# A change to a kernel

A Trainium2 kernel in raw Bass. Each change is traced through the code before it is run; then its result is given, and at the end why.

## The inputs

From the reference program:

~~~python
kernel_name = 'mk_xattn_seq_d2_seqx_r4_d86a6b'
~~~

The reference program's inputs, by name, type and shape:

~~~text
x: float32 [16, 512, 256]
ctx_1024: float32 [16, 64, 256]
itok_BxS_0_255: int32 [16, 512]
L0_xattn_gamma_q: float32 [256]
L0_xattn_gamma_kv: float32 [256]
L0_xattn_Wq: float32 [256, 256]
L0_xattn_Wk: float32 [256, 256]
L0_xattn_Wv: float32 [256, 256]
L0_xattn_Wo: float32 [256, 256]
L1_xattn_Wq: float32 [256, 256]
L1_xattn_bq: float32 [256]
L1_xattn_Wk: float32 [256, 256]
L1_xattn_bk: float32 [256]
L1_xattn_Wv: float32 [256, 256]
L1_xattn_bv: float32 [256]
L1_xattn_Wf: float32 [256, 256]
L1_xattn_bf: float32 [256]
L1_xattn_ln_gamma: float32 [256]
L1_xattn_ln_beta: float32 [256]
~~~

## The kernel

This version passes the check below. Parts that the changes do not touch are left out, as marked.

~~~python
import concourse.bass as bass
from concourse import mybir
from contextlib import ExitStack
B, T, D, K, H = 16, 512, 256, 64, 16
HD = D // H
P = 128
DC = D // P
TT = T // P
SHIFTS = 3
HPH = H // DC
EPS_RMS = 1.1920929e-07
EPS_DEN = 1e-06
LN_EPS = 1e-05
CT = B * K // P
RING = 3
C_ID, C_SEL, C_POS, C_EPS, C_END = 0, 128, 224, 225, 226
CENTRE, UP, DOWN = range(SHIFTS)
def xattn_pair(nc: bass.Bass, xT, ctx, ctxT, idx, vectors, wq0T, wk0T, wv0T, wo0T,
               wq1, wk1, wv1, wf1, bf1, ln_g, ln_b, consts, out):
    f32 = mybir.dt.float32
    f32r = mybir.dt.float32r
    i32 = mybir.dt.int32
    ALU = mybir.AluOpType
    ACT = mybir.ActivationFunctionType
    AX = mybir.AxisListType
    es = ExitStack()
    with es:
        def sb(name, shape, dt=f32):
            return es.enter_context(nc.sbuf_tensor(name, shape, dt))
        def sem(name):
            return es.enter_context(nc.semaphore(name))
        cst = sb("cst", [P, C_END])
        ident = cst[:, C_ID:C_ID + P]
# ... lines 34 to 36 left out
        vec = sb("vec", [P, 5, DC])
        bf_row = sb("bf_row", [P, D])
        lng_row = sb("lng_row", [P, D])
        lnb_row = sb("lnb_row", [P, D])
        minus_half = sb("minus_half", [P, CT])
        x_ring = sb("x_ring", [P, RING, DC, T])
# ... lines 43 to 45 left out
        vfd = sb("vfd", [P, B, D])
        k1T = sb("k1T", [P, DC, B * K])
# ... lines 48 to 61 left out
        att = qkp[:, SHIFTS:SHIFTS + 2, :].rearrange("p s (j d) -> p s j d", j=TT)
# ... lines 63 to 67 left out
        o_hi = sb("o_hi", [P, DC, T], f32r)
        o_lo = sb("o_lo", [P, DC, T], f32r)
        xp_hi = sb("xp_hi", [P, DC, T], f32r)
        xp_lo = sb("xp_lo", [P, DC, T], f32r)
        scT = sb("scT", [P, 2 * P])
        nmax = sb("nmax", [P, TT])
        ssum = sb("ssum", [P, TT])
        rsum = sb("rsum", [P, TT])
        enf = sb("enf", [P, TT, K])
        eT = sb("eT", [P, 2, P])
        stats = sb("stats", [P, TT, 6])
        mean_gap, mean2, nmean2, m2_sum, m2_part, gap_sq, var4, half_rstd = (sb(n, [P, TT]) for n in (
            "mean_gap", "mean2", "nmean2", "m2_sum", "m2_part", "gap_sq", "var4", "half_rstd"))
        rstd = sb("rstd", [P, TT])
        nbias = sb("nbias", [P, TT])
        bufs = sb("bufs", [P, 8, DC * T])
        xsq, q0, xpT, q1T = (bufs[:, n, :].rearrange("p (c t) -> p c t", c=DC) for n in (0, 3, 4, 5))
        zn, zo = (bufs[:, n, :].rearrange("p (j d) -> p j d", j=TT) for n in (6, 7))
        def rows(t):
            return t.rearrange("p a b -> p (a b)").rearrange("p (t d) -> p t d", d=D)
# ... lines 88 to 99 left out
        ps = es.enter_context(nc.psum_tensor("ps", [P, 8, 512], f32))
# ... lines 101 to 103 left out
        sc_rows = ps[:, 4, 2 * P:4 * P].rearrange("p (j n) -> p j n", n=K)
        ex = ps[:, 4, 0:2 * P].rearrange("p (j n) -> p j n", n=K)
        vec_in, cst_in, wk1_in, wkv_in, wq0_in, wv1_in, wf1_in, w1_in, ln_in, x_in, idx_in = map(sem, (
            "vec_in", "cst_in", "wk1_in", "wkv_in", "wq0_in", "wv1_in", "wf1_in", "w1_in", "ln_in", "x_in", "idx_in"))
# ... lines 108 to 119 left out
        den_ready, dcl_ready, rden_ready, wn_ready, vg_mm, att_ready, sum_ready, o_mm, oh_ready, ol_ready = map(sem, (
            "den_ready", "dcl_ready", "rden_ready", "wn_ready", "vg_mm", "att_ready", "sum_ready", "o_mm", "oh_ready", "ol_ready"))
        xp_mm, xp_ready, xph_ready, xpl_ready, q1_mm, q1_ready, scT_mm, scT_cp, sc_mm = map(sem, (
            "xp_mm", "xp_ready", "xph_ready", "xpl_ready", "q1_mm", "q1_ready", "scT_mm", "scT_cp", "sc_mm"))
        nmax_ready, ex_ready, rsum_ready, enf_ready = map(sem, (
            "nmax_ready", "ex_ready", "rsum_ready", "enf_ready"))
        eT_mm, eT_ready, z_mm = map(sem, ("eT_mm", "eT_ready", "z_mm"))
        stats_ready, parts_ready, gap_ready, mean_ready, var_ready, rstd_ready, nbias_ready = map(sem, (
            "stats_ready", "parts_ready", "gap_ready", "mean_ready", "var_ready", "rstd_ready", "nbias_ready"))
        kvs_zero = [sem(f"kvs_zero_{r}") for r in range(2)]
        kvs_in = [sem(f"kvs_in_{r}") for r in range(2)]
        zn_ready, zg_ready, zo_ready, out_done, last_zg, last_zo, last_out_done = map(sem, (
            "zn_ready", "zg_ready", "zo_ready", "out_done", "last_zg", "last_zo", "last_out_done"))
        def out_rows(j, at=0, cols=D):
            at += (j % 2) * D
            return ps[:, 6 + j // 2, at:at + cols]
        def tile_pair(t, u):
            return t[:, 2 * u:2 * u + 2, :].rearrange("p h k -> p (h k)")
        block = es.enter_context(nc.Block())
        def steps(step):
            for s in range(1, B + 4):
                e, a, f, b, n = (i if 0 <= i < B else None for i in (s, s - 1, s - 2, s - 3, s - 4))
                step(e, a, f, b, n)
        def f32_view(t):
            return t.bitcast(f32)
        K1_BANKS = (2, 3, 5, 4)
        KV_BANKS = (6, 7, 4, 0)
        V1_BANKS = (4, 5, 2, 3)
        VF_BANKS = (4, 5, 4, 5)
        Q0_BANKS = (1, 5)
        TURN_BANKS = (3, 2)
        O0_BANKS = (3, 2)
        Q1_BANKS = (4, 5)
        crossing = [kv_cross[:, 0, :, :], kv_cross[:, 1, :, :], w_hi["o0"][:, :, :], w_lo["o0"][:, :, :],
                    w_hi["q1"][:, :, :], w_lo["q1"][:, :, :], kv_cross[:, 0, :, :], kv_cross[:, 1, :, :]]
        @block.sync
        def _(sp):
            def weight(dst, src, done):
                sp.dma_start(dst, src.rearrange("(c p) e -> p c e", p=P)).then_inc(done, 16)
            def context_columns(n):
                cols = slice(n * 512, (n + 1) * 512)
                sp.dma_start(ctxT_sb[:, :, cols], ctxT[:, cols].rearrange("(c p) n -> p c n", p=P)).then_inc(ctxT_in[n], 16)
            def context_rows(n):
                sp.dma_start(ctx_sb[:, 4 * n:4 * n + 4, :],
                             ctx[n * 512:(n + 1) * 512, :].rearrange("(t p) d -> p t d", p=P)).then_inc(ctx_in[n], 16)
            def load(i):
                sp.dma_start(x_ring[:, i % RING, :, :], xT[i].rearrange("(c p) t -> p c t", p=P)).then_inc(x_in, 16)
                sp.dma_start(idx_ring[:, i % RING, :], idx[i].partition_broadcast(P)).then_inc(idx_in, 16)
            def cross(t):
                sp.wait_ge(kv_hi_done, 2 * t + 2)
                sp.wait_ge(kv_lo_done, 2 * t + 2)
                sp.dma_start(f32_view(kv0[K:P, 2 * t, :, :]), f32_view(crossing[t][0:K, :, :])).then_inc(kv_in[t], 16)
                sp.dma_start(f32_view(kv0[0:K, 2 * t + 1, :, :]), f32_view(crossing[t][K:P, :, :])).then_inc(kv_in[t], 16)
            def shifted(i):
                r = i % 2
                sp.wait_ge(kvs_zero[r], 1)
                sp.wait_ge(kv_in[i // 2], 32)
                if i > 1:
                    sp.wait_ge(kvs_in[r], 64 * (i // 2))
                    sp.wait_ge(vg_mm, 3 * (i - 2) + 2)
                for lo in (0, K):
                    sp.dma_start(f32_view(kvs[r][lo:lo + K - 1, 0, :, :]), f32_view(kv0[lo + 1:lo + K, i, :, :])).then_inc(kvs_in[r], 16)
                    sp.dma_start(f32_view(kvs[r][lo + 1:lo + K, 1, :, :]), f32_view(kv0[lo:lo + K - 1, i, :, :])).then_inc(kvs_in[r], 16)
            def final_rows(group):
                sp.wait_ge(vf_copied, 2 * group + 2)
                for half in range(2):
                    for odd in range(2):
                        sp.dma_start(vfd[half * K:(half + 1) * K, 8 * group + odd:8 * group + 8:2, :],
                                     vfn[odd * K:(odd + 1) * K, 4 * group:4 * group + 4, :]).then_inc(vfd_in, 16)
# ... lines 189 to 217 left out
            for t, v in ((lng_row, ln_g), (lnb_row, ln_b)):
                sp.dma_start(t[:, :], v.partition_broadcast(P)).then_inc(ln_in, 16)
            def step(e, a, f, b, n):
                if e is not None and e >= RING:
                    if e == RING:
                        final_rows(0)
                        final_rows(1)
                    sp.wait_ge(xp_ready, 2 * (e - RING) + 2)
                    sp.wait_ge(onehot_ready, e - RING + 1)
                    sp.wait_ge(x_in, 16 * e)
                    sp.wait_ge(idx_in, 16 * e)
                    load(e)
                if e is not None and e >= 2:
                    shifted(e)
            steps(step)
            for h in range(2):
                sp.wait_ge(last_zo, h + 1)
                sp.dma_start(out[B - 1, 2 * h * P:(2 * h + 2) * P, :].rearrange("(j p) d -> p j d", p=P),
                             zo[:, 2 * h:2 * h + 2, :]).then_inc(last_out_done, 16)
            sp.wait_ge(last_out_done, 16 * 2)
        @block.gpsimd
        def _(pool):
            G = nc.gpsimd
            G.memset(minus_half[:, :], -0.5).then_inc(half_set, 1)
            def clear_shifted(r):
                G.tensor_scalar(kvs[r][:, :, :, :].rearrange("p a m d -> p (a m d)"), minus_half[:, 0:1].broadcast_to([P, 4 * D]),
                                0.5, None, ALU.add).then_inc(kvs_zero[r], 1)
            pool.wait_ge(half_set, 1)
            clear_shifted(0)
            def context_scale(n):
                tiles = slice(4 * n, 4 * n + 4)
                pool.wait_ge(cms_done, 4 * n + 4)
                G.tensor_scalar(cmean[:, tiles], cms[:, tiles], 1.0 / D, EPS_RMS, ALU.mult, ALU.add).then_inc(cmean_done, 1)
                pool.wait_ge(cmean_done, n + 1)
                pool.wait_ge(half_set, 1)
                G.tensor_tensor(crs[:, tiles], cmean[:, tiles], minus_half[:, tiles], ALU.pow).then_inc(crs_done, 1)
            def split_x_lo(e):
                pool.wait_ge(xh_ready, 2 * e + 2)
                G.tensor_tensor(x_lo[:, :, :], x_ring[:, e % RING, :, :], f32_view(x_hi[:, :, :]), ALU.subtract).then_inc(xl_ready, 2)
            context_scale(0)
            split_x_lo(0)
            context_scale(1)
            pool.wait_ge(kv_mm, CT)
            clear_shifted(1)
            def step(e, a, f, b, n):
                if n is not None:
                    pool.wait_ge(stats_ready, n + 1)
                    mean_e, m2_e, mean_o, m2_o = (stats[:, :, i] for i in (1, 2, 4, 5))
                    G.tensor_tensor(mean_gap[:, :], mean_e, mean_o, ALU.subtract).then_inc(gap_ready, 1)
                    G.tensor_tensor(m2_sum[:, :], m2_e, m2_o, ALU.add).then_inc(parts_ready, 1)
                    pool.wait_ge(gap_ready, 2 * n + 1)
                    G.tensor_tensor(gap_sq[:, :], mean_gap[:, :], mean_gap[:, :], ALU.mult).then_inc(gap_ready, 1)
                    pool.wait_ge(parts_ready, n + 1)
                    G.tensor_scalar(m2_part[:, :], m2_sum[:, :], 4.0 / D, 4.0 * LN_EPS, ALU.mult, ALU.add).then_inc(var_ready, 1)
                    G.tensor_tensor(mean2[:, :], mean_e, mean_o, ALU.add).then_inc(mean_ready, 1)
                    pool.wait_ge(gap_ready, 2 * n + 2)
                    pool.wait_ge(var_ready, 2 * n + 1)
                    G.tensor_tensor(var4[:, :], m2_part[:, :], gap_sq[:, :], ALU.add).then_inc(var_ready, 1)
                    pool.wait_ge(mean_ready, 2 * n + 1)
                    G.tensor_scalar(nmean2[:, :], mean2[:, :], -1.0, None, ALU.mult).then_inc(mean_ready, 1)
                    pool.wait_ge(var_ready, 2 * n + 2)
                    G.tensor_tensor(half_rstd[:, :], var4[:, :], minus_half[:, 0:TT], ALU.pow).then_inc(rstd_ready, 1)
                    pool.wait_ge(rstd_ready, n + 1)
                    pool.wait_ge(mean_ready, 2 * n + 2)
                    G.tensor_tensor(rstd[:, :], half_rstd[:, :], half_rstd[:, :], ALU.add).then_inc(nbias_ready, 1)
                    G.tensor_tensor(nbias[:, :], nmean2[:, :], half_rstd[:, :], ALU.mult).then_inc(nbias_ready, 1)
                if n is not None and n < B - 1:
                    pool.wait_ge(zn_ready, 2 * n + 2)
                    if n == 0:
                        pool.wait_ge(ln_in, 16 * 2)
                    else:
                        pool.wait_ge(out_done, 16 * n)
                    G.tensor_tensor(zo, zn, lng_row[:, :].unsqueeze(1).broadcast_to([P, TT, D]), ALU.mult).then_inc(zg_ready, 1)
                    pool.wait_ge(zg_ready, n + 1)
                    G.tensor_tensor(zo, zo, lnb_row[:, :].unsqueeze(1).broadcast_to([P, TT, D]), ALU.add).then_inc(zo_ready, 1)
                if e is not None:
                    split_x_lo(e)
                if n is not None and n < B - 1:
                    pool.wait_ge(zo_ready, n + 1)
                    pool.dma_start(out[n].rearrange("(j p) d -> p j d", p=P), zo).then_inc(out_done, 16)
            steps(step)
            pool.wait_ge(out_done, 16 * (B - 1))
        @block.tensor
        def _(pe):
            mm = nc.tensor.matmul
            def keys1(n, e):
                i = 2 * n + e
                for c in range(DC):
                    last = mm(ps[:, K1_BANKS[i], :], raw["k1"][:, c, e * P:(e + 1) * P], ctxT_sb[:, c, n * 512:(n + 1) * 512],
                              start=(c == 0), stop=(c == DC - 1))
                last.then_inc(k1_mm, 1)
            def product(o, hi, lo, m_hi, m_lo, start, stop, done=None):
                mm(o, hi, m_hi, start=start, stop=False)
                mm(o, lo, m_hi, start=False, stop=False)
                last = mm(o, hi, m_lo, start=False, stop=stop)
                if stop and done is not None:
                    last.then_inc(done, 1)
                return last
            def keys_values0(t):
                n, cols = t // 4, slice((t % 4) * P, (t % 4 + 1) * P)
                if t < 2:
                    for c in range(DC):
                        last = mm(ps[:, KV_BANKS[t], :].rearrange("p (m d) -> p m d", m=2), ctxT_sb[:, c, cols], wkv[:, :, c, :],
                                  start=(c == 0), stop=(c == DC - 1))
                    last.then_inc(kv_mm, 1)
                    return
                if t >= 4:
# ... lines 325 to 329 left out
            def values1(n, e):
                cols = slice(e * P, (e + 1) * P)
                for c in range(DC):
                    product(ps[:, V1_BANKS[2 * n + e], :], v1_hi[:, c, cols], v1_lo[:, c, cols], ct_hi[n][:, c, :], ct_lo[n][:, c, :],
                            c == 0, c == DC - 1, v1_mm)
            def final_values(pair):
                for t in (2 * pair, 2 * pair + 1):
                    for c in range(DC):
                        last = mm(ps[:, VF_BANKS[pair], (t % 2) * D:(t % 2 + 1) * D], v1T[:, c, t * P:(t + 1) * P], wf_raw[:, c, :],
                                  start=(c == 0), stop=(c == DC - 1))
                last.then_inc(vf_mm, 1)
            def weight(name, c, e):
                return (t[name][:, c, e * P:(e + 1) * P] for t in (w_hi, w_lo))
            def shift_rows(i, s, m):
                return kv0[:, i, m, :] if s == CENTRE else kvs[i % 2][:, s - UP, m, :]
            def picked_keys(a, s, bank0):
                for g in range(DC):
                    i = mm(ps[:, bank0 + g, :], shift_rows(a, s, 0)[:, g * P:(g + 1) * P], onehot[:, a % 2, :], start=True, stop=True)
                i.then_inc(kg_mm, 1)
            def picked_values(f, s, bank0):
                for j in range(TT):
                    i = mm(ps[:, bank0 + j // 2, (j % 2) * D:(j % 2 + 1) * D], onehot[:, f % 2, j * P:(j + 1) * P],
                           shift_rows(f, s, 1),
                           start=True, stop=True)
                i.then_inc(vg_mm, 1)
            def centre_keys(a):
                pe.wait_ge(onehot_ready, a + 1)
                pe.wait_ge(kv_in[a // 2], 32)
                picked_keys(a, CENTRE, 2)
            def up_keys(a):
                pe.wait_ge(kvs_in[a % 2], 64 * (a // 2 + 1))
                picked_keys(a, UP, 6)
            def queries0(a, e):
                for c in range(DC):
                    product(ps[:, Q0_BANKS[e], :], *weight("q0", c, e), x_hi[:, c, :], x_lo[:, c, :], c == 0, c == DC - 1, q0_mm)
            def head_sums(a):
                pe.wait_ge(qk_ready, 3 * a + 3)
                pe.wait_ge(xsq_ready, a + 1)
                for g in range(DC):
                    for s in range(SHIFTS + 1):
                        i = mm(ps[32 * s:32 * s + 32, 0, :], sum_sel[:, g if s < SHIFTS else 2, :],
                               qk[:, s, g, :] if s < SHIFTS else xsq[:, g, :], start=(g == 0), stop=(g == DC - 1))
                i.then_inc(s_mm, 1)
# ... lines 373 to 408 left out
            def step(e, a, f, b, n):
# ... lines 410 to 479 left out
                def queries1(i):
                    for c in range(DC):
                        product(ps[:, Q1_BANKS[i], :], *weight("q1", c, i), xp_hi[:, c, :], xp_lo[:, c, :], c == 0, c == DC - 1, q1_mm)
# ... lines 483 to 486 left out
                if a is not None:
                    if n is not None:
                        pe.wait_ge(zn_ready, 2 * n + 2)
                    up_keys(a)
                if a is not None:
# ... lines 492 to 497 left out
                if a is not None:
                    pe.wait_ge(sum_ready, 2 * f + 1)
                    picked_keys(a, DOWN, 0)
                if f is not None:
# ... lines 502 to 508 left out
                if b is not None:
# ... lines 510 to 517 left out
                    else:
                        pe.wait_ge(zn_ready, 2 * n + 2)
                    for j in range(TT):
                        for c in range(DC):
                            mm(out_rows(j, c * P, P), xpT[:, c, j * P:(j + 1) * P], ident,
                               is_transpose=True, start=(j % 2 == 0 and c == 0), stop=False, skip_group_check=True)
                    pe.wait_ge(scT_cp, b + 1)
                    for u in range(2):
                        i = nc.tensor.transpose(ps[:, 4, (2 + u) * P:(3 + u) * P], scT[:, u * P:(u + 1) * P], ident)
                    i.then_inc(sc_mm, 1)
                if a is not None:
                    head_sums(a)
            for s in range(2, B + 4):
                e, a, f, b, n = (i if 0 <= i < B else None for i in (s, s - 1, s - 2, s - 3, s - 4))
                step(e, a, f, b, n)
        @block.scalar
        def _(act):
            A = nc.scalar.activation
            act.dma_start(raw["k1"], wk1.rearrange("(c p) e -> p c e", p=P)).then_inc(wk1_in, 16)
            act.dma_start(vec[:, :, :], vectors).then_inc(vec_in, 16)
            act.dma_start(raw["v0"], wv0T.rearrange("(c p) e -> p c e", p=P)).then_inc(wkv_in, 16)
            act.dma_start(raw["q0"], wq0T.rearrange("(c p) e -> p c e", p=P)).then_inc(wq0_in, 16)
            act.wait_ge(half_set, 1)
            A(warm[:, :], minus_half[:, 0:1], ACT.Gelu)
            def split_context(n):
                act.wait_ge(ctxT_in[n], 16)
                A(ct_hi[n][:, :, :], ctxT_sb[:, :, n * 512:(n + 1) * 512], ACT.Copy).then_inc(ct_hi_ready, 1)
            def context_squares(n):
                act.wait_ge(ctx_in[n], 16)
                for t in range(4 * n, 4 * n + 4):
                    if t:
                        act.wait_ge(cms_done, t)
                    A(scT[:, :], ctx_sb[:, t, :], ACT.Square, accum_out=cms[:, t:t + 1]).then_inc(cms_done, 1)
            def copy_keys1(n, e):
                act.wait_ge(k1_mm, 2 * n + e + 1)
                if n == 0 and e == 0:
                    act.wait_ge(vec_in, 16)
                A(k1T[:, e, n * 512:(n + 1) * 512], ps[:, K1_BANKS[2 * n + e], :], ACT.Gelu,
                  bias=vec[:, 3, e:e + 1]).then_inc(k1_copied, 1)
            def copy_values1(n, e):
                act.wait_ge(v1_mm, 2 * n + e + 1)
                A(v1T[:, e, n * 512:(n + 1) * 512], ps[:, V1_BANKS[2 * n + e], :], ACT.Gelu,
                  bias=vec[:, 4, e:e + 1]).then_inc(v1_copied, 1)
            def round_keys_values(t):
                act.wait_ge(kv_mm, t + 1)
                act.wait_ge(crs_done, t // 4 + 1)
                if t >= 6:
                    act.wait_ge(kv_in[t - 6], 32)
                for odd, dst in ((0, kv0[0:K, 2 * t, :, :]), (1, crossing[t][K:P, :, :])):
                    half = slice(odd * K, (odd + 1) * K)
                    A(dst.rearrange("p m d -> p (m d)"), ps[half, KV_BANKS[t % 4], :], ACT.Identity,
                      bias=0.0, scale=crs[half, t:t + 1]).then_inc(kv_hi_done, 1)
            def split_x_hi(e):
                act.wait_ge(x_in, 16 * e + 16)
                if e > 0:
                    act.wait_ge(q0_mm, 2 * e)
                A(x_hi[:, :, :], x_ring[:, e % RING, :, :], ACT.Copy).then_inc(xh_ready, 2)
            def copy_q0(a, g):
                act.wait_ge(q0_mm, 2 * a + g + 1)
                A(q0[:, g, :], ps[:, Q0_BANKS[g], :], ACT.Copy).then_inc(q0_cp, 1)
            def square_x(a):
                if a > 0:
                    act.wait_ge(s_mm, a)
                A(xsq, x_ring[:, a % RING, :, :], ACT.Square).then_inc(xsq_ready, 1)
# ... lines 582 to 599 left out
            def step(e, a, f, b, n):
                def normalise(tiles):
                    act.wait_ge(nbias_ready, 2 * n + 2)
                    if n > 0:
                        act.wait_ge(zg_ready, n)
                    for j in tiles:
                        i = A(zn[:, j, :], out_rows(j), ACT.Identity,
                              bias=nbias[:, j:j + 1], scale=rstd[:, j:j + 1])
                    i.then_inc(zn_ready, 1)
                if n is not None:
                    act.wait_ge(nmax_ready, n + 1)
                    for j in range(TT):
                        A(ex[:, j, :], sc_rows[:, j, :], ACT.Exp, bias=nmax[:, j:j + 1],
                          accum_out=ssum[:, j:j + 1]).then_inc(ex_ready, 1)
                if f is not None:
                    act.wait_ge(s_mm, f + 1)
                    A(s_sb[:, :], ps[:, 0, :], ACT.Relu, bias=den_eps).then_inc(s_cp, 1)
                if b is not None:
                    for g in range(DC):
                        act.wait_ge(o_mm, 2 * b + g + 1)
                        A(o_hi[:, g, :], ps[:, TURN_BANKS[g], :], ACT.Copy).then_inc(oh_ready, 1)
                if f is not None:
                    act.wait_ge(sT_mm, f + 1)
                    by_row = w.rearrange("p s j h -> p j s h")
                    A(by_row, by_row, ACT.Square).then_inc(w_ready, 1)
                if n is not None:
                    act.wait_ge(eT_mm, n + 1)
                    A(eT[:, :, :].rearrange("p a t -> p (a t)"), ps[:, 4, 2 * P:4 * P], ACT.Copy).then_inc(eT_ready, 1)
                if a is not None and f is not None:
                    copy_q0(a, 0)
                    if f == 0:
                        for i in range(DC):
                            copy_values1(0, i)
                    square_x(a)
                if b is not None:
                    for g in (1, 0):
                        act.wait_ge(xp_ready, 2 * b + (2 - g))
                        A(xp_hi[:, g, :], xpT[:, g, :], ACT.Copy).then_inc(xph_ready, 1)
                if n is not None:
                    normalise(range(2, TT))
                if a is not None and f is not None:
                    if f == 0:
                        for i in range(DC):
                            copy_values1(1, i)
                    copy_q0(a, 1)
                if n is not None:
                    normalise(range(0, 2))
                if b is not None:
                    for i in range(DC):
                        act.wait_ge(q1_mm, 2 * b + i + 1)
                        last = A(q1T[:, i, :], ps[:, Q1_BANKS[i], :], ACT.Gelu, bias=vec[:, 2, i:i + 1])
                    last.then_inc(q1_ready, 1)
                if e is not None:
                    split_x_hi(e)
                if b is not None:
                    act.wait_ge(scT_mm, b + 1)
                    A(scT[:, :], ps[:, 4, 0:2 * P], ACT.Copy).then_inc(scT_cp, 1)
            steps(step)
        @block.vector
        def _(dve):
            V = nc.vector
            def context_remainder(n):
                dve.wait_ge(ct_hi_ready, n + 1)
                V.tensor_tensor(ct_lo[n][:, :, :], ctxT_sb[:, :, n * 512:(n + 1) * 512], f32_view(ct_hi[n][:, :, :]),
                                ALU.subtract).then_inc(ct_lo_ready, 1)
            def keys_values_remainder(t):
                dve.wait_ge(kv_hi_done, 2 * t + 2)
                for odd, hi, dst in ((0, kv0[0:K, 2 * t, :, :], crossing[t][0:K, :, :]),
                                     (1, crossing[t][K:P, :, :], kv0[K:P, 2 * t + 1, :, :])):
                    half = slice(odd * K, (odd + 1) * K)
                    V.scalar_tensor_tensor(dst.rearrange("p m d -> p (m d)"), ps[half, KV_BANKS[t % 4], :], crs[half, t:t + 1],
                                           f32_view(hi).rearrange("p m d -> p (m d)"), ALU.mult, ALU.subtract).then_inc(kv_lo_done, 1)
            dve.wait_ge(vec_in, 16)
            dve.wait_ge(wkv_in, 16 * 2)
            for m in range(2):
                for c in range(DC):
                    V.tensor_scalar(wkv[:, m, c, :], wkv[:, m, c, :], vec[:, 1, c:c + 1], None, ALU.mult).then_inc(wkv_folded, 1)
            context_remainder(0)
            dve.wait_ge(wkv_folded, 4)
            for c in range(DC):
                V.tensor_copy(wkv_hi[:, c, :, :], wkv[:, :, c, :]).then_inc(wkv_hi_ready, 1)
            for c in range(DC):
                dve.wait_ge(wkv_hi_ready, c + 1)
                V.tensor_tensor(wkv_lo[:, c, :, :], wkv[:, :, c, :], f32_view(wkv_hi[:, c, :, :]), ALU.subtract).then_inc(wkv_ready, 1)
            dve.wait_ge(wq0_in, 16)
            for c in range(DC):
                V.tensor_scalar(w_hi["q0"][:, c, :], raw["q0"][:, c, :], vec[:, 0, c:c + 1], None, ALU.mult).then_inc(wq0_hi_ready, 1)
            for c in range(DC):
                dve.wait_ge(wq0_hi_ready, c + 1)
                last = V.scalar_tensor_tensor(w_lo["q0"][:, c, :], raw["q0"][:, c, :], vec[:, 0, c:c + 1],
                                              f32_view(w_hi["q0"][:, c, :]), ALU.mult, ALU.subtract)
            last.then_inc(wq0_ready, 1)
            def copy_final_values(pair):
                tiles = slice(2 * pair, 2 * pair + 2)
                dve.wait_ge(vf_mm, pair + 1)
                if pair == 0:
                    dve.wait_ge(wf1_in, 16 * 2)
                V.tensor_tensor(vfn[:, tiles, :], ps[:, VF_BANKS[pair], :].rearrange("p (t d) -> p t d", d=D),
                                bf_row[:, :].unsqueeze(1).broadcast_to([P, 2, D]), ALU.add).then_inc(vf_copied, 1)
            def build_onehot(a):
                dve.wait_ge(idx_in, 16 * a + 16)
                if a > 1:
                    dve.wait_ge(vg_mm, 3 * (a - 1))
                V.tensor_scalar(onehot[:, a % 2, :], idx_ring[:, a % RING, :], pos, None, ALU.is_equal).then_inc(onehot_ready, 1)
# ... lines 704 to 710 left out
            def picked(bank0):
                return ps[:, bank0:bank0 + 2, :]
            def att_flat(i):
                return att[:, i, :, :].rearrange("p (a j) d -> p a (j d)", a=2)
            def attend(f, i, s, bank0, dst):
                dve.wait_ge(vg_mm, 3 * f + i + 1)
                V.tensor_tensor(dst.rearrange("p a (h d) -> p (a h) d", d=HD),
                                picked(bank0).rearrange("p a (h d) -> p (a h) d", d=HD),
                                wn[:, s, :, :].rearrange("p j h -> p (j h)").unsqueeze(2).broadcast_to([P, TT * H, HD]),
                                ALU.mult).then_inc(att_ready, 1)
# ... lines 721 to 736 left out
            def step(e, a, f, b, n):
# ... lines 738 to 767 left out
                if n is not None:
                    dve.wait_ge(z_mm, n + 1)
                    for j in range(TT):
                        i = V.bn_stats(stats[:, j, :], out_rows(j))
                    i.then_inc(stats_ready, 1)
                if f is not None:
                    dve.wait_ge(wn_ready, f + 1)
# ... lines 775 to 777 left out
                if b is not None:
                    for g in (1, 0):
                        dve.wait_ge(xp_mm, 2 * b + (2 - g))
                        V.tensor_tensor(xpT[:, g, :], ps[:, O0_BANKS[g], :], x_ring[:, b % RING, g, :], ALU.add).then_inc(xp_ready, 1)
                    for g in (1, 0):
                        dve.wait_ge(xph_ready, 2 * b + (2 - g))
                        V.tensor_tensor(xp_lo[:, g, :], xpT[:, g, :], f32_view(xp_hi[:, g, :]), ALU.subtract).then_inc(xpl_ready, 1)
                if f is not None:
                    attend(f, 1, DOWN, 0, picked(0))
                    dve.wait_ge(att_ready, 3 * f + 2)
                    if b is not None:
                        dve.wait_ge(sum_ready, 2 * b + 2)
                    V.tensor_tensor(att_flat(1), picked(0), att_flat(0), ALU.add).then_inc(sum_ready, 1)
                if f == 0:
                    dve.wait_ge(w1_in, 16 * 2)
                    for t in range(2, 6):
                        dve.wait_ge(kv_in[t], 32)
                    for i, name in enumerate(("o0", "q1")):
                        V.tensor_copy(w_hi[name][:, :, :], raw[name]).then_inc(w1_hi_ready, 1)
                        dve.wait_ge(w1_hi_ready, i + 1)
                        V.tensor_tensor(w_lo[name][:, :, :], raw[name], f32_view(w_hi[name][:, :, :]), ALU.subtract).then_inc(w1_ready, 1)
                if a is not None and f is not None:
                    multiply_keys(a, CENTRE, 2)
                    if f == 0:
                        copy_final_values(0)
                    multiply_keys(a, UP, 6)
                    multiply_keys(a, DOWN, 0)
                if f is not None:
                    attend(f, 2, CENTRE, 2, picked(2))
                if b is not None:
                    dve.wait_ge(sc_mm, b + 1)
                    V.tensor_reduce(nmax[:, :], sc_rows, AX.X, ALU.max, negate=True).then_inc(nmax_ready, 1)
            steps(step)
            dve.wait_ge(ln_in, 16 * 2)
            for h in range(2):
                pair = slice(2 * h, 2 * h + 2)
                dve.wait_ge(zn_ready, 2 * B)
                if h == 0:
                    dve.wait_ge(out_done, 16 * (B - 1))
                V.tensor_tensor(zo[:, pair, :], zn[:, pair, :], lng_row[:, :].unsqueeze(1).broadcast_to([P, 2, D]), ALU.mult).then_inc(last_zg, 1)
                dve.wait_ge(last_zg, h + 1)
                V.tensor_tensor(zo[:, pair, :], zo[:, pair, :], lnb_row[:, :].unsqueeze(1).broadcast_to([P, 2, D]), ALU.add).then_inc(last_zo, 1)
def shape_constants():
    import numpy as np
    c = np.zeros((P, C_END), np.float32)
    r = np.arange(P)
    c[r, C_ID + r] = 1.0
    for g in range(DC):
        c[r, C_SEL + 32 * g + HPH * g + r // HD] = 1.0
    c[:, C_SEL + 64] = 16.0 * EPS_DEN / D
    c[:, C_POS] = r % K
    c[96, C_EPS] = 16.0 * EPS_DEN * EPS_RMS
    return c
def kernel(**inputs):
# ... lines 832 to 848 left out
    args = [nc.dram_tensor(k, v.shape, mybir.dt.from_np(v.dtype), kind="ExternalInput").ap() for k, v in arrays.items()]
    args.append(nc.dram_tensor("out", (B, T, D), mybir.dt.float32, kind="ExternalOutput").ap())
# ... lines 851 to 854 left out
~~~

## The check

Each version is built for the chip and then run in the instruction-level simulator with its race detector on. The run must end, and the outputs must be finite and agree with the reference within bounds. A version can fail by a data race, a semaphore race, a deadlock, NaN or inf, wrong values, a read of memory that it has not written, or a refusal by the build. The simulator fills memory that was never written with NaN and refuses most reads of bytes that still belong to an earlier tile.

## Change 1, to the kernel above

~~~diff
--- before.py
+++ after.py
@@ -130,6 +130,12 @@
         kvs_in = [sem(f"kvs_in_{r}") for r in range(2)]
         zn_ready, zg_ready, zo_ready, out_done, last_zg, last_zo, last_out_done = map(sem, (
             "zn_ready", "zg_ready", "zo_ready", "out_done", "last_zg", "last_zo", "last_out_done"))
+        half_sum, half_turn, half_oh, half_ol, half_xp_mm, half_xp, half_xph, half_xpl, half_q1_mm, half_q1 = map(sem, (
+            "half_sum", "half_turn", "half_oh", "half_ol", "half_xp_mm", "half_xp", "half_xph", "half_xpl", "half_q1_mm", "half_q1"))
+        half_scT, half_scT_cp, half_sc, half_nmax, half_ex, half_rsum, half_enf, half_eT_mm, half_eT, half_z = map(sem, (
+            "half_scT", "half_scT_cp", "half_sc", "half_nmax", "half_ex", "half_rsum", "half_enf", "half_eT_mm", "half_eT", "half_z"))
+        half_stats, half_parts, half_gap, half_var, half_pow, half_nbias, half_zn = map(sem, (
+            "half_stats", "half_parts", "half_gap", "half_var", "half_pow", "half_nbias", "half_zn"))
         def out_rows(j, at=0, cols=D):
             at += (j % 2) * D
             return ps[:, 6 + j // 2, at:at + cols]
@@ -137,11 +143,26 @@
             return t[:, 2 * u:2 * u + 2, :].rearrange("p h k -> p (h k)")
         block = es.enter_context(nc.Block())
         def steps(step):
-            for s in range(1, B + 4):
+            for s in range(1, B + 2):
                 e, a, f, b, n = (i if 0 <= i < B else None for i in (s, s - 1, s - 2, s - 3, s - 4))
                 step(e, a, f, b, n)
         def f32_view(t):
             return t.bitcast(f32)
+        LAST = B - 1
+        HALF_TURN, HALF_O0, HALF_Q1, HALF_SC, HALF_ET, HALF_OUT = (0, 1), (5, 2), ((3, 0), (4, 1)), (5, 2), (3, 4), (0, 1)
+        def half_rows(h):
+            return slice(2 * h * P, (2 * h + 2) * P)
+        def half_bank(bank):
+            return ps[:, bank, :].rearrange("p (c t) -> p c t", c=DC)
+        def half_out(h, i, at=0, cols=D):
+            return ps[:, HALF_OUT[h], i * D + at:i * D + at + cols]
+        def half_scores(h):
+            return ps[:, HALF_SC[h], 2 * P:3 * P].rearrange("p (i n) -> p i n", n=K)
+        def half_exps(h):
+            return ps[:, HALF_SC[h], 0:P].rearrange("p (i n) -> p i n", n=K)
+        eT_last = sb("eT_last", [K, 2, P])
+        half_eT_rows = (eT[0:K, :, :], eT_last[:, :, :])
+        zo_last, zn_last = (bufs[:, n, :].rearrange("p (j d) -> p j d", j=TT) for n in (1, 2))
         K1_BANKS = (2, 3, 5, 4)
         KV_BANKS = (6, 7, 4, 0)
         V1_BANKS = (4, 5, 2, 3)
@@ -233,7 +254,7 @@
             for h in range(2):
                 sp.wait_ge(last_zo, h + 1)
                 sp.dma_start(out[B - 1, 2 * h * P:(2 * h + 2) * P, :].rearrange("(j p) d -> p j d", p=P),
-                             zo[:, 2 * h:2 * h + 2, :]).then_inc(last_out_done, 16)
+                             zo_last[:, 2 * h:2 * h + 2, :]).then_inc(last_out_done, 16)
             sp.wait_ge(last_out_done, 16 * 2)
         @block.gpsimd
         def _(pool):
@@ -259,43 +280,57 @@
             context_scale(1)
             pool.wait_ge(kv_mm, CT)
             clear_shifted(1)
+            def norm_factors(n):
+                pool.wait_ge(stats_ready, n + 1)
+                mean_e, m2_e, mean_o, m2_o = (stats[:, :, i] for i in (1, 2, 4, 5))
+                G.tensor_tensor(mean_gap[:, :], mean_e, mean_o, ALU.subtract).then_inc(gap_ready, 1)
+                G.tensor_tensor(m2_sum[:, :], m2_e, m2_o, ALU.add).then_inc(parts_ready, 1)
+                pool.wait_ge(gap_ready, 2 * n + 1)
+                G.tensor_tensor(gap_sq[:, :], mean_gap[:, :], mean_gap[:, :], ALU.mult).then_inc(gap_ready, 1)
+                pool.wait_ge(parts_ready, n + 1)
+                G.tensor_scalar(m2_part[:, :], m2_sum[:, :], 4.0 / D, 4.0 * LN_EPS, ALU.mult, ALU.add).then_inc(var_ready, 1)
+                G.tensor_tensor(mean2[:, :], mean_e, mean_o, ALU.add).then_inc(mean_ready, 1)
+                pool.wait_ge(gap_ready, 2 * n + 2)
+                pool.wait_ge(var_ready, 2 * n + 1)
+                G.tensor_tensor(var4[:, :], m2_part[:, :], gap_sq[:, :], ALU.add).then_inc(var_ready, 1)
+                pool.wait_ge(mean_ready, 2 * n + 1)
+                G.tensor_scalar(nmean2[:, :], mean2[:, :], -1.0, None, ALU.mult).then_inc(mean_ready, 1)
+                pool.wait_ge(var_ready, 2 * n + 2)
+                G.tensor_tensor(half_rstd[:, :], var4[:, :], minus_half[:, 0:TT], ALU.pow).then_inc(rstd_ready, 1)
+                pool.wait_ge(rstd_ready, n + 1)
+                pool.wait_ge(mean_ready, 2 * n + 2)
+                G.tensor_tensor(rstd[:, :], half_rstd[:, :], half_rstd[:, :], ALU.add).then_inc(nbias_ready, 1)
+                G.tensor_tensor(nbias[:, :], nmean2[:, :], half_rstd[:, :], ALU.mult).then_inc(nbias_ready, 1)
+            def scale_rows(n):
+                pool.wait_ge(zn_ready, 2 * n + 2)
+                if n == 0:
+                    pool.wait_ge(ln_in, 16 * 2)
+                else:
+                    pool.wait_ge(out_done, 16 * n)
+                G.tensor_tensor(zo, zn, lng_row[:, :].unsqueeze(1).broadcast_to([P, TT, D]), ALU.mult).then_inc(zg_ready, 1)
+                pool.wait_ge(zg_ready, n + 1)
+                G.tensor_tensor(zo, zo, lnb_row[:, :].unsqueeze(1).broadcast_to([P, TT, D]), ALU.add).then_inc(zo_ready, 1)
+            def write_rows(n):
+                pool.wait_ge(zo_ready, n + 1)
+                pool.dma_start(out[n].rearrange("(j p) d -> p j d", p=P), zo).then_inc(out_done, 16)
             def step(e, a, f, b, n):
                 if n is not None:
-                    pool.wait_ge(stats_ready, n + 1)
-                    mean_e, m2_e, mean_o, m2_o = (stats[:, :, i] for i in (1, 2, 4, 5))
-                    G.tensor_tensor(mean_gap[:, :], mean_e, mean_o, ALU.subtract).then_inc(gap_ready, 1)
-                    G.tensor_tensor(m2_sum[:, :], m2_e, m2_o, ALU.add).then_inc(parts_ready, 1)
-                    pool.wait_ge(gap_ready, 2 * n + 1)
-                    G.tensor_tensor(gap_sq[:, :], mean_gap[:, :], mean_gap[:, :], ALU.mult).then_inc(gap_ready, 1)
-                    pool.wait_ge(parts_ready, n + 1)
-                    G.tensor_scalar(m2_part[:, :], m2_sum[:, :], 4.0 / D, 4.0 * LN_EPS, ALU.mult, ALU.add).then_inc(var_ready, 1)
-                    G.tensor_tensor(mean2[:, :], mean_e, mean_o, ALU.add).then_inc(mean_ready, 1)
-                    pool.wait_ge(gap_ready, 2 * n + 2)
-                    pool.wait_ge(var_ready, 2 * n + 1)
-                    G.tensor_tensor(var4[:, :], m2_part[:, :], gap_sq[:, :], ALU.add).then_inc(var_ready, 1)
-                    pool.wait_ge(mean_ready, 2 * n + 1)
-                    G.tensor_scalar(nmean2[:, :], mean2[:, :], -1.0, None, ALU.mult).then_inc(mean_ready, 1)
-                    pool.wait_ge(var_ready, 2 * n + 2)
-                    G.tensor_tensor(half_rstd[:, :], var4[:, :], minus_half[:, 0:TT], ALU.pow).then_inc(rstd_ready, 1)
-                    pool.wait_ge(rstd_ready, n + 1)
-                    pool.wait_ge(mean_ready, 2 * n + 2)
-                    G.tensor_tensor(rstd[:, :], half_rstd[:, :], half_rstd[:, :], ALU.add).then_inc(nbias_ready, 1)
-                    G.tensor_tensor(nbias[:, :], nmean2[:, :], half_rstd[:, :], ALU.mult).then_inc(nbias_ready, 1)
-                if n is not None and n < B - 1:
-                    pool.wait_ge(zn_ready, 2 * n + 2)
-                    if n == 0:
-                        pool.wait_ge(ln_in, 16 * 2)
-                    else:
-                        pool.wait_ge(out_done, 16 * n)
-                    G.tensor_tensor(zo, zn, lng_row[:, :].unsqueeze(1).broadcast_to([P, TT, D]), ALU.mult).then_inc(zg_ready, 1)
-                    pool.wait_ge(zg_ready, n + 1)
-                    G.tensor_tensor(zo, zo, lnb_row[:, :].unsqueeze(1).broadcast_to([P, TT, D]), ALU.add).then_inc(zo_ready, 1)
+                    norm_factors(n)
+                    scale_rows(n)
                 if e is not None:
                     split_x_lo(e)
-                if n is not None and n < B - 1:
-                    pool.wait_ge(zo_ready, n + 1)
-                    pool.dma_start(out[n].rearrange("(j p) d -> p j d", p=P), zo).then_inc(out_done, 16)
+                if n is not None:
+                    write_rows(n)
             steps(step)
+            norm_factors(LAST - 1)
+            scale_rows(LAST - 1)
+            write_rows(LAST - 1)
+            for h in range(2):
+                cols = slice(2 * h, 2 * h + 2)
+                pool.wait_ge(half_var, h + 1)
+                G.tensor_tensor(rstd[:, cols], var4[:, cols], minus_half[:, 0:2], ALU.pow).then_inc(half_pow, 1)
+                pool.wait_ge(half_pow, h + 1)
+                G.tensor_tensor(nbias[:, cols], mean2[:, cols], rstd[:, cols], ALU.mult).then_inc(half_nbias, 1)
             pool.wait_ge(out_done, 16 * (B - 1))
         @block.tensor
         def _(pe):
@@ -527,9 +562,82 @@
                     i.then_inc(sc_mm, 1)
                 if a is not None:
                     head_sums(a)
-            for s in range(2, B + 4):
+            for s in range(2, B + 2):
                 e, a, f, b, n = (i if 0 <= i < B else None for i in (s, s - 1, s - 2, s - 3, s - 4))
                 step(e, a, f, b, n)
+            def older_transposed(n):
+                pe.wait_ge(enf_ready, n + 1)
+                for pair in range(2):
+                    i = nc.tensor.transpose(ps[:, 4, (2 + pair) * P:(3 + pair) * P], tile_pair(enf, pair), ident)
+                i.then_inc(eT_mm, 1)
+            def older_output(n):
+                pe.wait_ge(eT_ready, n + 1)
+                for u in range(2):
+                    for h in range(2):
+                        half = slice(h * K, (h + 1) * K)
+                        i = mm(out_rows(2 * h + u), eT[half, u, :], vfd[half, n, :], start=False, stop=True, skip_group_check=True)
+                i.then_inc(z_mm, 1)
+            def half_product(name, h, outs, hi, lo, done):
+                for i in range(DC):
+                    for c in range(DC):
+                        product(outs[i], *weight(name, c, i), hi[:, c, half_rows(h)], lo[:, c, half_rows(h)],
+                                c == 0, c == DC - 1, done)
+            def half_project(h):
+                pe.wait_ge(half_oh, h + 1)
+                pe.wait_ge(half_ol, h + 1)
+                half_product("o0", h, [ps[:, HALF_O0[h], i * 2 * P:(i + 1) * 2 * P] for i in range(DC)], o_hi, o_lo, half_xp_mm)
+            def half_queries(h):
+                pe.wait_ge(half_xph, h + 1)
+                pe.wait_ge(half_xpl, h + 1)
+                half_product("q1", h, [ps[:, HALF_Q1[h][i], 0:2 * P] for i in range(DC)], xp_hi, xp_lo, half_q1_mm)
+            def half_score(h):
+                keys = slice(h * K, (h + 1) * K)
+                pe.wait_ge(half_q1, h + 1)
+                for c in range(DC):
+                    i = mm(ps[keys, HALF_SC[h], 0:2 * P], k1T[:, c, LAST * K:(LAST + 1) * K], q1T[:, c, half_rows(h)],
+                           start=(c == 0), stop=(c == DC - 1))
+                i.then_inc(half_scT, 1)
+            def half_back(h):
+                for i in range(2):
+                    for c in range(DC):
+                        mm(half_out(h, i, c * P, P), xpT[:, c, (2 * h + i) * P:(2 * h + i + 1) * P], ident,
+                           is_transpose=True, start=(i == 0 and c == 0), stop=False, skip_group_check=True)
+            def half_score_rows(h):
+                keys = slice(h * K, (h + 1) * K)
+                pe.wait_ge(half_scT_cp, h + 1)
+                for i in range(2):
+                    t = nc.tensor.transpose(half_scores(h)[:, i, :], scT[keys, i * P:(i + 1) * P], ident[keys, keys])
+                t.then_inc(half_sc, 1)
+            def half_output(h):
+                pe.wait_ge(half_enf, h + 1)
+                for i in range(2):
+                    t = nc.tensor.transpose(ps[0:K, HALF_ET[h], i * P:(i + 1) * P], enf[:, 2 * h + i, :], ident)
+                t.then_inc(half_eT_mm, 1)
+                pe.wait_ge(half_eT, h + 1)
+                for i in range(2):
+                    t = mm(half_out(h, i), half_eT_rows[h][:, i, :], vfd[0:K, LAST, :], start=False, stop=True, skip_group_check=True)
+                t.then_inc(half_z, 1)
+            for h in range(2):
+                pe.wait_ge(half_sum, h + 1)
+                for g in range(DC):
+                    for i in range(2):
+                        t = nc.tensor.transpose(ps[:, HALF_TURN[h], (2 * g + i) * P:(2 * g + i + 1) * P],
+                                                att[:, 0, 2 * h + i, g * P:(g + 1) * P], ident)
+                t.then_inc(half_turn, 1)
+            older_transposed(LAST - 1)
+            half_project(0)
+            older_output(LAST - 1)
+            half_project(1)
+            half_queries(0)
+            half_queries(1)
+            half_score(0)
+            half_score_rows(0)
+            half_score(1)
+            half_score_rows(1)
+            half_back(0)
+            half_back(1)
+            half_output(0)
+            half_output(1)
         @block.scalar
         def _(act):
             A = nc.scalar.activation
@@ -655,6 +763,48 @@
                     act.wait_ge(scT_mm, b + 1)
                     A(scT[:, :], ps[:, 4, 0:2 * P], ACT.Copy).then_inc(scT_cp, 1)
             steps(step)
+            act.wait_ge(nmax_ready, LAST)
+            for j in range(TT):
+                A(ex[:, j, :], sc_rows[:, j, :], ACT.Exp, bias=nmax[:, j:j + 1],
+                  accum_out=ssum[:, j:j + 1]).then_inc(ex_ready, 1)
+            for h in range(2):
+                act.wait_ge(half_turn, h + 1)
+                A(o_hi[:, :, half_rows(h)], half_bank(HALF_TURN[h]), ACT.Copy).then_inc(half_oh, 1)
+            act.wait_ge(eT_mm, LAST)
+            A(eT[:, :, :].rearrange("p a t -> p (a t)"), ps[:, 4, 2 * P:4 * P], ACT.Copy).then_inc(eT_ready, 1)
+            for h in range(2):
+                act.wait_ge(half_xp, h + 1)
+                A(xp_hi[:, :, half_rows(h)], xpT[:, :, half_rows(h)], ACT.Copy).then_inc(half_xph, 1)
+            for h in range(2):
+                for e in range(DC):
+                    act.wait_ge(half_q1_mm, 2 * h + e + 1)
+                    i = A(q1T[:, e, half_rows(h)], ps[:, HALF_Q1[h][e], 0:2 * P], ACT.Gelu, bias=vec[:, 2, e:e + 1])
+                i.then_inc(half_q1, 1)
+            for h in range(2):
+                keys = slice(h * K, (h + 1) * K)
+                act.wait_ge(half_scT, h + 1)
+                A(scT[keys, :], ps[keys, HALF_SC[h], 0:2 * P], ACT.Copy).then_inc(half_scT_cp, 1)
+            act.wait_ge(nbias_ready, 2 * LAST)
+            act.wait_ge(zg_ready, LAST - 1)
+            for h in range(2):
+                for j in (2 * h, 2 * h + 1):
+                    i = A(zn[:, j, :], out_rows(j), ACT.Identity, bias=nbias[:, j:j + 1], scale=rstd[:, j:j + 1])
+                i.then_inc(zn_ready, 1)
+            for h in range(2):
+                act.wait_ge(half_nmax, h + 1)
+                for i in range(2):
+                    j = 2 * h + i
+                    A(half_exps(h)[:, i, :], half_scores(h)[:, i, :], ACT.Exp, bias=nmax[:, j:j + 1],
+                      accum_out=ssum[:, j:j + 1]).then_inc(half_ex, 1)
+            for h in range(2):
+                act.wait_ge(half_eT_mm, h + 1)
+                A(half_eT_rows[h].rearrange("p a t -> p (a t)"), ps[0:K, HALF_ET[h], 0:2 * P], ACT.Copy).then_inc(half_eT, 1)
+            for h in range(2):
+                act.wait_ge(half_nbias, h + 1)
+                for i in range(2):
+                    j = 2 * h + i
+                    last = A(zn_last[:, j, :], half_out(h, i), ACT.Identity, bias=nbias[:, j:j + 1], scale=rstd[:, j:j + 1])
+                last.then_inc(half_zn, 1)
         @block.vector
         def _(dve):
             V = nc.vector
@@ -808,15 +958,62 @@
                     dve.wait_ge(sc_mm, b + 1)
                     V.tensor_reduce(nmax[:, :], sc_rows, AX.X, ALU.max, negate=True).then_inc(nmax_ready, 1)
             steps(step)
+            dve.wait_ge(att_ready, 3 * LAST + 3)
+            dve.wait_ge(sum_ready, 2 * LAST + 1)
+            for h in range(2):
+                V.tensor_tensor(att_flat(0)[:, h, :], ps[:, 2 + h, :], att_flat(1)[:, h, :], ALU.add).then_inc(half_sum, 1)
+            dve.wait_ge(ex_ready, TT * LAST)
+            V.reciprocal(rsum[:, :], ssum[:, :]).then_inc(rsum_ready, 1)
+            dve.wait_ge(rsum_ready, LAST)
+            V.tensor_tensor(enf[:, :, :], ex, rsum[:, :].unsqueeze(2).broadcast_to([P, TT, K]), ALU.mult).then_inc(enf_ready, 1)
+            for h in range(2):
+                dve.wait_ge(half_oh, h + 1)
+                V.tensor_tensor(o_lo[:, :, half_rows(h)], half_bank(HALF_TURN[h]), f32_view(o_hi[:, :, half_rows(h)]),
+                                ALU.subtract).then_inc(half_ol, 1)
+            for h in range(2):
+                dve.wait_ge(half_xp_mm, 2 * h + 2)
+                V.tensor_tensor(xpT[:, :, half_rows(h)], half_bank(HALF_O0[h]), x_ring[:, LAST % RING, :, half_rows(h)],
+                                ALU.add).then_inc(half_xp, 1)
+                dve.wait_ge(half_xph, h + 1)
+                V.tensor_tensor(xp_lo[:, :, half_rows(h)], xpT[:, :, half_rows(h)], f32_view(xp_hi[:, :, half_rows(h)]),
+                                ALU.subtract).then_inc(half_xpl, 1)
+            dve.wait_ge(z_mm, LAST)
+            for j in range(TT):
+                i = V.bn_stats(stats[:, j, :], out_rows(j))
+            i.then_inc(stats_ready, 1)
+            for h in range(2):
+                dve.wait_ge(half_sc, h + 1)
+                V.tensor_reduce(nmax[:, 2 * h:2 * h + 2], half_scores(h), AX.X, ALU.max, negate=True).then_inc(half_nmax, 1)
+            for h in range(2):
+                cols = slice(2 * h, 2 * h + 2)
+                dve.wait_ge(half_ex, 2 * h + 2)
+                V.reciprocal(rsum[:, cols], ssum[:, cols]).then_inc(half_rsum, 1)
+                dve.wait_ge(half_rsum, h + 1)
+                V.tensor_tensor(enf[:, cols, :], half_exps(h), rsum[:, cols].unsqueeze(2).broadcast_to([P, 2, K]),
+                                ALU.mult).then_inc(half_enf, 1)
+            for h in range(2):
+                cols = slice(2 * h, 2 * h + 2)
+                dve.wait_ge(half_z, h + 1)
+                for i in range(2):
+                    last = V.bn_stats(stats[:, 2 * h + i, :], half_out(h, i))
+                last.then_inc(half_stats, 1)
+                dve.wait_ge(half_stats, h + 1)
+                mean_e, m2_e, mean_o, m2_o = (stats[:, cols, i] for i in (1, 2, 4, 5))
+                V.tensor_tensor(mean_gap[:, cols], mean_e, mean_o, ALU.subtract)
+                V.scalar_tensor_tensor(m2_sum[:, cols], m2_e, D * LN_EPS, m2_o, ALU.add, ALU.add)
+                V.scalar_tensor_tensor(nmean2[:, cols], mean_e, -1.0, mean_o, ALU.mult, ALU.subtract).then_inc(half_parts, 1)
+                dve.wait_ge(half_parts, h + 1)
+                V.scalar_tensor_tensor(gap_sq[:, cols], mean_gap[:, cols], 0.25, mean_gap[:, cols], ALU.mult, ALU.mult).then_inc(half_gap, 1)
+                V.tensor_scalar(mean2[:, cols], nmean2[:, cols], 0.5, None, ALU.mult)
+                dve.wait_ge(half_gap, h + 1)
+                V.scalar_tensor_tensor(var4[:, cols], m2_sum[:, cols], 1.0 / D, gap_sq[:, cols], ALU.mult, ALU.add).then_inc(half_var, 1)
             dve.wait_ge(ln_in, 16 * 2)
             for h in range(2):
                 pair = slice(2 * h, 2 * h + 2)
-                dve.wait_ge(zn_ready, 2 * B)
-                if h == 0:
-                    dve.wait_ge(out_done, 16 * (B - 1))
-                V.tensor_tensor(zo[:, pair, :], zn[:, pair, :], lng_row[:, :].unsqueeze(1).broadcast_to([P, 2, D]), ALU.mult).then_inc(last_zg, 1)
+                dve.wait_ge(half_zn, h + 1)
+                V.tensor_tensor(zo_last[:, pair, :], zn_last[:, pair, :], lng_row[:, :].unsqueeze(1).broadcast_to([P, 2, D]), ALU.mult).then_inc(last_zg, 1)
                 dve.wait_ge(last_zg, h + 1)
-                V.tensor_tensor(zo[:, pair, :], zo[:, pair, :], lnb_row[:, :].unsqueeze(1).broadcast_to([P, 2, D]), ALU.add).then_inc(last_zo, 1)
+                V.tensor_tensor(zo_last[:, pair, :], zo_last[:, pair, :], lnb_row[:, :].unsqueeze(1).broadcast_to([P, 2, D]), ALU.add).then_inc(last_zo, 1)
 def shape_constants():
     import numpy as np
     c = np.zeros((P, C_END), np.float32)
~~~

### Trace

1. Hunks, in order.
- 27 new `half_*` semaphores.
- `steps` ends at s = 17; bank tables over banks 0-5; `eT_last` [64, 2, 128]; `zo_last`, `zn_last` = `bufs` 1, 2.
- Sync stores from `zo_last`.
- GpSimd: stage n becomes three functions, run again for n = 14, then `rstd`, `nbias` by halves.
- TensorE, ScalarE, VectorE: tails for batch 14 (stage n) and batch 15 (halves h = 0, 1); the `zn_ready` and `out_done` waits leave the VectorE tail.

2. Counts. Steps 1-17 are unchanged; s = 17 has f = 15, b = 14, n = 13. At loop end `att_ready` = 48, `nmax_ready` = 15, `zg_ready` = 14, `zn_ready` = 28. Tail waits: `att_ready` 48, `nmax_ready` 15, `zg_ready` 14, `ex_ready` 60 (56 + 4), `nbias_ready` 30, `zn_ready` 30 (two more increments), `out_done` 240. The increments behind `sum_ready` 31 and `rsum_ready`, `enf_ready`, `eT_mm`, `z_mm` 15 are partly left out; the printed waits `2 * f + 1` and `n + 1` give the same values.

3. Cycle? ScalarE blocks on `nbias_ready` 30 after the `scT` copies. That needs `stats_ready` 15, which VectorE gives after `z_mm` 15 and `half_xpl` 2. `older_output` needs only `eT_ready` 15, and `half_xph` 2 precedes the blocking point on ScalarE. `half_var` needs `half_z`, which needs the Exp halves after `zn`; GpSimd waits for `half_var` only after `write_rows(14)`. No wait points backwards.

4. Ordering basis. The Trainium skill, PSUM — Partial Sum Buffer, states that matmuls complete in program order, that the ScalarE and VectorE queues are strict FIFO, and that two engines on one bank and quadrant collide. Banks are followed below with that.

5. Banks 0, 1.
- Turn transposes wait `half_sum`, issued after `sum_ready` 31, which closes VectorE's `picked(0)` read.
- ScalarE reads after `half_turn`, VectorE after `half_oh`, so they never share a bank.
- `half_queries` writes bank 0 (h = 0) and bank 1 (h = 1) after `half_project` waited `half_ol` 1 and 2.
- `half_back` overwrites after `half_q1` 1 and 2, both waited in `half_score`.
- `bn_stats` waits `half_z`; the `zn_last` read comes through `half_var`, `half_nbias`.

6. Banks 5, 2.
- Bank 5 was last read by the Gelu of batch 14. `half_project(0)` waits `half_oh` 1, incremented by a later ScalarE instruction.
- Bank 2 was read for `half_sum` 1, which TensorE waited.
- Two groups share a bank, columns 0:256 and 256:512; the first stops before the second starts, and a start clears bits only. VectorE waits `half_xp_mm` 2 and 4.
- `half_score` overwrites after `half_xpl`. Then `half_scT`, `half_scT_cp`, `half_sc`, `half_nmax`, `half_ex` pass the bank along one engine at a time.

7. Banks 3, 4.
- Bank 3: `half_sum` 2 precedes `half_queries(0)`.
- Bank 4: Exp, `ex_ready` 60, `enf_ready` 15, transposes, `eT_mm`, copy, `eT_ready` 15 waited in `older_output`, then `half_queries(1)`.
- `half_output` writes partitions 0:64 after `half_q1`.
- Row tiles: `older_output` sends rows 0:64 to bank 6 and rows 64:128 to bank 7; `half_score_rows` uses bank 5 for h = 0 and bank 2 for h = 1. Different row tiles never meet in a bank.

8. Accumulation. `half_back` starts once per bank and fills 4 × 128 columns with fp32 transposes, which set the written bits by the page in step 4. No start hits banks 0 or 1 before the `start=False` matmuls of `half_output`, so these add.

9. Does `out_rows(2 * h + u)` match `eT[half, u, :]`? `tile_pair` puts `enf` index 2u + h on rows h·64. The printed transpose of `scT[:, u * P:(u + 1) * P]` makes index 2u + h the columns u of partition half h, which is token tile 2h + u if half h holds tokens 256h onward. The matmul filling `scT` in the loop is left out. For batch 15 the whole chain is printed: tile 2h + i in scores, `enf`, `half_out` and the store. The turn column `(2 * g + i) * P` matches `half_bank`.

10. Shared small buffers.
- `nmax`, `ssum`: VectorE waited `ex_ready` 60 and `rsum_ready` 15 before the halves.
- `enf`: rewritten after `half_ex`, downstream of `half_sc`, later on TensorE than `older_transposed`.
- `eT[0:K]`: rewritten after `half_eT_mm`, later than `older_output`.
- `stats`, `mean_gap`, `m2_sum`, `nmean2`, `mean2`, `gap_sq`, `var4`: does VectorE overwrite what GpSimd still reads for n = 14? `half_z` follows `half_eT`, incremented by ScalarE after `act.wait_ge(nbias_ready, 2 * LAST)`. Each GpSimd read either feeds a semaphore that GpSimd waited on before the two `nbias_ready` increments or is one of them. That wait closes it.
- `rstd`, `nbias`: GpSimd rewrites after `pool.wait_ge(zn_ready, 30)`.
- Half 1 touches columns 2:4 while GpSimd reads 0:2.

11. Same-engine reads on VectorE. `gap_sq` and `mean2` wait `half_parts`; `var4` waits `half_gap`. `mean_gap`, `m2_sum` and `mean2` carry no increment of their own, but each precedes an incrementing instruction in the FIFO queue that its reader waits on.

12. Arithmetic. Old: rstd = 2·(4·m2/D + 4ε + gap²)^-0.5. New: (m2/D + ε + gap²/4)^-0.5, the same value. `nbias` = −(mean_e + mean_o)/2 · rstd in both.

13. Removed waits. `out_done` guarded `zo` and `zn_ready` guarded `zn`; the tail now uses `bufs` 1 and 2. ScalarE writes `zn_last`, `half_zn` orders VectorE's read, `last_zo` orders the store. Other views of `bufs` 1 and 2 would be in lines left out.

14. Legality and space. GpSimd's new operands are all SBUF. Each new VectorE instruction has at most one PSUM input, and its SBUF inputs start at partition 0. `scT[keys]` and `ident[keys, keys]` start together at 0 or 64. About 102 named semaphores plus 27 stay under the 256 on the core, of which some are reserved. `eT_last` adds 1 KiB; the total cannot be formed. It is allocated after `nc.Block()` is entered, about which the Trainium skill does not say.

15. Weighing. No fault shows in the printed lines. What remains lies outside them: space, the late allocation, unseen views of `bufs`. The riskiest new access is VectorE's rewrite of `stats` and `nmean2` against GpSimd's batch 14 reads, closed by `act.wait_ge(nbias_ready, 2 * LAST)` through `half_eT` and `half_z`. The version should pass.

Verdict before the run: it passes the check (chance of passing: 72 in 100).

### Result

The version passed the check.

## Why change 1 passed

A near version failed with a data race:

~~~text
PsumBankConflict: PSUM bank conflict (core 0): Activation READ(ps) and the earlier PE WRITE(ps) both use PSUM bank 3, partitions 0-31, and nothing orders them: the earlier instruction is PE instruction #1584 and engine Activation is only synchronized with PE instructions through #1578.
Prior Instruction I-2794 :  PE Matmult out=[dt.float32@ps_set+1792:[[4096, 128], [1, 256]]] in=[dt.float32r@xp_lo_set+512:[[1024, 128], [1, 256]], dt.float32r@wh_q1_set+384:[[512, 128], [1, 128]]] start_tensor_calc=False stop_tensor_calc=True tile_size=(128, 128) tile_position=(0, 0)  update:S[half_q1_mm]++1
[cut]
~~~

From that version to this one (the hunks that bear on the fault; 7 others are left out):

~~~diff
--- before.py
+++ after.py
@@ -150,13 +150,17 @@
             return t.bitcast(f32)
         LAST = B - 1
-        HALF_TURN, HALF_O0, HALF_Q1, HALF_SC, HALF_ET = (0, 1), (5, 2), (3, 0), (1, 5), (3, 0)
+        HALF_TURN, HALF_O0, HALF_Q1, HALF_SC, HALF_ET, HALF_OUT = (0, 1), (5, 2), ((3, 0), (4, 1)), (5, 2), (3, 4), (0, 1)
         def half_rows(h):
             return slice(2 * h * P, (2 * h + 2) * P)
         def half_bank(bank):
             return ps[:, bank, :].rearrange("p (c t) -> p c t", c=DC)
+        def half_out(h, i, at=0, cols=D):
+            return ps[:, HALF_OUT[h], i * D + at:i * D + at + cols]
         def half_scores(h):
             return ps[:, HALF_SC[h], 2 * P:3 * P].rearrange("p (i n) -> p i n", n=K)
         def half_exps(h):
             return ps[:, HALF_SC[h], 0:P].rearrange("p (i n) -> p i n", n=K)
+        eT_last = sb("eT_last", [K, 2, P])
+        half_eT_rows = (eT[0:K, :, :], eT_last[:, :, :])
         zo_last, zn_last = (bufs[:, n, :].rearrange("p (j d) -> p j d", j=TT) for n in (1, 2))
         K1_BANKS = (2, 3, 5, 4)
@@ -574,17 +578,17 @@
                         i = mm(out_rows(2 * h + u), eT[half, u, :], vfd[half, n, :], start=False, stop=True, skip_group_check=True)
                 i.then_inc(z_mm, 1)
-            def half_product(name, h, bank, hi, lo, done):
+            def half_product(name, h, outs, hi, lo, done):
                 for i in range(DC):
                     for c in range(DC):
-                        product(ps[:, bank, i * 2 * P:(i + 1) * 2 * P], *weight(name, c, i), hi[:, c, half_rows(h)], lo[:, c, half_rows(h)],
+                        product(outs[i], *weight(name, c, i), hi[:, c, half_rows(h)], lo[:, c, half_rows(h)],
                                 c == 0, c == DC - 1, done)
             def half_project(h):
                 pe.wait_ge(half_oh, h + 1)
                 pe.wait_ge(half_ol, h + 1)
-                half_product("o0", h, HALF_O0[h], o_hi, o_lo, half_xp_mm)
+                half_product("o0", h, [ps[:, HALF_O0[h], i * 2 * P:(i + 1) * 2 * P] for i in range(DC)], o_hi, o_lo, half_xp_mm)
             def half_queries(h):
                 pe.wait_ge(half_xph, h + 1)
                 pe.wait_ge(half_xpl, h + 1)
-                half_product("q1", h, HALF_Q1[h], xp_hi, xp_lo, half_q1_mm)
+                half_product("q1", h, [ps[:, HALF_Q1[h][i], 0:2 * P] for i in range(DC)], xp_hi, xp_lo, half_q1_mm)
             def half_score(h):
                 keys = slice(h * K, (h + 1) * K)
@@ -772,4 +776,13 @@
                 act.wait_ge(half_xp, h + 1)
                 A(xp_hi[:, :, half_rows(h)], xpT[:, :, half_rows(h)], ACT.Copy).then_inc(half_xph, 1)
+            for h in range(2):
+                for e in range(DC):
+                    act.wait_ge(half_q1_mm, 2 * h + e + 1)
+                    i = A(q1T[:, e, half_rows(h)], ps[:, HALF_Q1[h][e], 0:2 * P], ACT.Gelu, bias=vec[:, 2, e:e + 1])
+                i.then_inc(half_q1, 1)
+            for h in range(2):
+                keys = slice(h * K, (h + 1) * K)
+                act.wait_ge(half_scT, h + 1)
+                A(scT[keys, :], ps[keys, HALF_SC[h], 0:2 * P], ACT.Copy).then_inc(half_scT_cp, 1)
             act.wait_ge(nbias_ready, 2 * LAST)
             act.wait_ge(zg_ready, LAST - 1)
@@ -778,13 +791,4 @@
                     i = A(zn[:, j, :], out_rows(j), ACT.Identity, bias=nbias[:, j:j + 1], scale=rstd[:, j:j + 1])
                 i.then_inc(zn_ready, 1)
-            for h in range(2):
-                for e in range(DC):
-                    act.wait_ge(half_q1_mm, 2 * h + e + 1)
-                    i = A(q1T[:, e, half_rows(h)], ps[:, HALF_Q1[h], e * 2 * P:(e + 1) * 2 * P], ACT.Gelu, bias=vec[:, 2, e:e + 1])
-                i.then_inc(half_q1, 1)
-            for h in range(2):
-                keys = slice(h * K, (h + 1) * K)
-                act.wait_ge(half_scT, h + 1)
-                A(scT[keys, :], ps[keys, HALF_SC[h], 0:2 * P], ACT.Copy).then_inc(half_scT_cp, 1)
             for h in range(2):
                 act.wait_ge(half_nmax, h + 1)
~~~

The tightest place is the q1 product of batch 15, where ScalarE reads group e while TensorE goes on to the next group. The rule comes from the Trainium skill, PSUM — Partial Sum Buffer: two engines on one bank and quadrant collide even on disjoint columns. The near version had `HALF_Q1` = (3, 0) and wrote `ps[:, bank, i * 2 * P:(i + 1) * 2 * P]`, so both groups of half 0 shared bank 3. `act.wait_ge(half_q1_mm, 2 * h + e + 1)` with value 1 covers only group 0, six matmuls. The message fits: ScalarE is synchronized through #1578, and the prior write is #1584, six later, reading `xp_lo` and `wh_q1` with `stop_tensor_calc=True` and incrementing `half_q1_mm`. Its output offset 1792 = 3 · 512 + 256 is bank 3, columns 256:512, which is group 1. The reading instruction is cut from the message, but the only ScalarE read that waits for group 0 and not yet for group 1 is the Gelu for h = 0, e = 0.

The passing version sets `HALF_Q1` = ((3, 0), (4, 1)) and writes `ps[:, HALF_Q1[h][i], 0:2 * P]`: four groups, four banks, so each wait covers every q1 write to the bank read. Later writes to these banks follow `half_q1` 2, waited in `half_score(1)`. `HALF_O0` still packs two groups per bank, protected by `dve.wait_ge(half_xp_mm, 2 * h + 2)`. The chip was not run.

The trace in hindsight. Steps 5 to 7 decided it: each bank was passed along one engine at a time, and step 6 checked `half_xp_mm` 2 and 4 for the shared bank. The Gelu read under `half_q1_mm`, where the near version broke, was not traced by itself. Step 14's "About 102 named semaphores" cannot be checked: the printed lines give 55 (11 + 10 + 9 + 4 + 3 + 7 + 2 + 2 + 7); the rest are left out, so the total was a guess. Steps 2, 9 and 13 rested on left-out lines. The pass settles, for the simulator, space, the late `eT_last` allocation, the tile order and other views of `bufs` 1 and 2.

To carry over. When a change packs two matmul groups into one PSUM bank and quadrant, check that the reader's wait value covers the last group written there, not only the columns it reads, or that the later group waits for the reader. A per-group wait is safe where each group has its own bank, if later writes to that bank follow the read and any other engine's access to it is ordered too.
